# A change to a kernel

A Trainium2 kernel in raw Bass. Each change is traced through the code before it is run; then its result is given, and at the end why.

## The inputs

From the reference program:

~~~python
kernel_name = 'mk_audio_tower_d1_tok_audfeat1024_r4_d98b23'
~~~

The reference program's inputs, by name, type and shape:

~~~text
x: float32 [32, 750, 256]
L0_attn_Wq: float32 [256, 256]
L0_attn_Wk: float32 [256, 256]
L0_attn_Wv: float32 [256, 256]
L0_attn_Wb: float32 [256, 4]
L0_attn_conv_q_w: float32 [256, 4]
L0_attn_conv_k_w: float32 [256, 4]
L0_attn_conv_v_w: float32 [256, 4]
L0_attn_fir_short_w: float32 [4, 64, 3]
L0_attn_fir_long_w: float32 [4, 64, 63]
L0_attn_mlp_w1: float32 [288, 512]
L0_attn_mlp_b1: float32 [512]
L0_attn_mlp_w2: float32 [512, 16]
L0_attn_mlp_b2: float32 [16]
L0_attn_gate_log_temp: float32 [4]
L0_attn_o_norm_w: float32 [64]
L0_attn_Wo: float32 [256, 256]
L0_ffn_proj_w: float32 [6, 256]
L0_ffn_anchors: float32 [6, 6]
L0_ffn_routing_temp: float32 []
L0_ffn_w1: float32 [6, 256, 128]
L0_ffn_w2: float32 [6, 128, 256]
~~~

## The kernel

This version passes the check below. Parts that the changes do not touch are left out, as marked.

~~~python
from contextlib import ExitStack
import concourse.bass as bass
from concourse import mybir
F32 = mybir.dt.float32
ALU = mybir.AluOpType
ACT = mybir.ActivationFunctionType
AX = mybir.AxisListType
P = 128
D = 256
HALF = D // P
SEG, STEP = 256, 2
BLK = 3
T = BLK * P
# ... lines 14 to 19 stand in the diff
NE, DE, ND = 6, 128, 6
SC = 32
NQ = P // SC
QT, KBT, KT, KTOK, VTOK = (n * HALF * T for n in range(5))
RQ = 5 * HALF * T
VBS = RQ + NM
AW = VBS + NM
HF, XNT, FSF = (n * HALF * T for n in range(3))
BW = 3 * HALF * T
class Signal:
    def __init__(self, sem, per, primed=1):
        self.sem, self.per, self.primed = sem, per, primed
    def now(self, it, k=None):
        return self.sem, (it + self.primed) * self.per + (self.per if k is None else k)
    def before(self, it, back=1):
        return self.sem, (it + (self.primed - back + 1)) * self.per
def even_heads_first(blk, h):
    return (h % 2) * (NM // 2) + blk * (NH // 2) + h // 2
def audio_tower(nc, x, w, out):
    NB = x.shape[0]
    NSYS = NB * NM * NQ // P
    with ExitStack() as ctx:
        def sem(name):
            return ctx.enter_context(nc.semaphore(name))
        def banks():
            return [c.enter_context(nc.psum_tensor(f"bank{n}", [P, 512], F32)) for n in range(8)]
        signals = []
        def signal(name, per=1, primed=1):
            signals.append(Signal(sem(name), per, primed))
            return signals[-1]
        dram = {
            "packa": nc.dram_tensor("packa", [NB, P, AW], F32, kind="Internal").ap(),
            "packb": nc.dram_tensor("packb", [NB, P, BW], F32, kind="Internal").ap(),
            "systems": nc.dram_tensor("systems", [NB * NM * NQ, SC, SC], F32, kind="Internal").ap(),
            "fl": nc.dram_tensor("fl", [NB, P, BLK * D], F32, kind="Internal").ap(),
            "taps": nc.dram_tensor("taps", [D, 512], F32, kind="Internal").ap(),
            "toeplitz": nc.dram_tensor("toeplitz", [P, D, TW], F32, kind="Internal").ap(),
        }
        c = ctx
        bank = banks()
        def sb(name, shape):
            return ctx.enter_context(nc.sbuf_tensor(name, shape, F32))
        ident = sb("ident", [P, P])
        upper = sb("upper", [P, 2 * P])
        expanded = ctx.enter_context(nc.semaphore("expanded"))
        shared = dict(expanded=expanded, NB=NB, NSYS=NSYS, dram=dram, bank=bank, ident=ident, upper=upper)
        make_constants(nc, ctx, ident, upper)
# ... lines 67 to 73 stand in the diff
        @block.gpsimd
        def _(pool):
            pool.memset(ident[:, :], 0.0).then_inc(made, 1)
            pool.memset(upper[:, 0:P], 1.0).then_inc(made, 1)
            pool.memset(upper[:, P:], -1.0).then_inc(made, 1)
            pool.wait_ge(made, 3)
            pool.affine_select(out=ident[:, :], in_=ident[:, :], compare_op=ALU.not_equal, fill=1.0,
                               base=0, pattern=[[-1, P]], channel_multiplier=1).then_inc(made, 1)
            pool.affine_select(out=upper[:, 0:P], in_=upper[:, 0:P], compare_op=ALU.is_ge, fill=0.0,
                               base=0, pattern=[[1, P]], channel_multiplier=-1).then_inc(made, 1)
# ... lines 84 to 92 left out
def first_phase(nc, x, w, shared, v_all):
    NB, dram, bank, ident, upper, expanded = (shared[k] for k in ("NB", "dram", "bank", "ident", "upper", "expanded"))
    with ExitStack() as c:
        def sb(name, shape):
            return c.enter_context(nc.sbuf_tensor(name, shape, F32))
        signals = []
        def signal(name, per=1, primed=1):
            signals.append(Signal(c.enter_context(nc.semaphore(name)), per, primed))
            return signals[-1]
        loaded = c.enter_context(nc.semaphore("p1_weights"))
        setup = c.enter_context(nc.semaphore("p1_setup"))
        started = c.enter_context(nc.semaphore("p1_started"))
        wqkv = sb("wqkv", [P, HALF, 3 * D])
        HV = 3 * NH
# ... lines 107 to 115 left out
        pa = [sb(f"pa{s}", [P, AW]) for s in range(2)]
        pb = [sb(f"pb{s}", [P, 2 * HALF * T]) for s in range(2)]
# ... lines 118 to 123 left out
        VT = sb("VT", [P, HALF, T])
# ... lines 125 to 135 left out
        RR = sb("RR", [P, BLK, 2, NH])
# ... lines 137 to 146 left out
        at_stored = signal("at_stored", 16 * NQ)
# ... lines 148 to 199 left out
        with nc.Block() as block:
# ... lines 201 to 211 left out
            def _(sp):
                for n, name in enumerate(("Wq", "Wk", "Wv")):
                    sp.dma_start(wqkv[:, :, n * D:(n + 1) * D],
                                 w[name].rearrange("(a p) n -> p a n", a=HALF)).then_inc(loaded, 16)
                    sp.dma_start(convw[:, n * HALF:(n + 1) * HALF, :],
                                 w[f"conv_{name[1]}_w"].rearrange("(a p) k -> p a k", a=HALF)).then_inc(loaded, 16)
                sp.wait_ge(started, 2)
                sp.dma_start(wb[:, :, 2 * NH:], w["Wb"].rearrange("(a p) n -> p a n", a=HALF)).then_inc(loaded, 16)
                sp.dma_start(firw[:, :, :], w["fir_short_w"].rearrange("(a g) v k -> (g v) a k", a=HALF)).then_inc(loaded, 16)
                sp.dma_start(flw[:, :, :], w["fir_long_w"].rearrange("(a g) v k -> (g v) a k", a=HALF)).then_inc(loaded, 16)
                sp.wait_ge(loaded, 16 * 9)
                sp.wait_ge(setup, 5)
                sp.dma_start(dram["taps"].rearrange("(a p) n -> p a n", a=HALF), flr[:, :, :]).then_inc(loaded, 16)
                sp.wait_ge(loaded, 16 * 10)
            @block.gpsimd
            def _(pool):
                pool.memset(flr[:, :, :], 0.0).then_inc(setup, 1)
                pool.memset(xs[0][:, BLK - 1, :], 0.0).then_inc(setup, 1)
                pool.memset(xs[1][:, BLK - 1, :], 0.0).then_inc(setup, 1)
                pool.wait_ge(loaded, 16 * 9)
                pool.wait_ge(setup, 3)
                for a in range(HALF):
                    pool.tensor_copy(flr[:, a, P - 1:P - 1 + FL], flw[:, a, ::-1]).then_inc(setup, 1)
                pool.wait_ge(setup, 5)
        with nc.Block() as block:
            @block.sync
            def _(sp):
                def load_x(n, s):
                    sp.wait_ge(*attn_ready.before(n, 2))
                    sp.dma_start(xs[s][:, 0:2, :], x[n, 0:2 * SEG, :].rearrange(
                        "(b p two) n -> p b two n", b=2, two=STEP)[:, :, 0, :]).then_inc(x_loaded[s].sem, 16)
                    rows = (x.shape[1] - 2 * SEG) // STEP
                    sp.dma_start(xs[s][0:rows, 2, :], x[n, 2 * SEG:2 * SEG + rows * STEP, :].rearrange(
                        "(p two) n -> p two n", two=STEP)[:, 0, :]).then_inc(x_loaded[s].sem, 16)
                def store_fs(c):
                    sp.wait_ge(*fs_copied.now(c))
                    sp.dma_start(dram["packb"][c][:, FSF:FSF + HALF * T], fsk[:, :]).then_inc(fs_stored.sem, 16)
                def store_h(a, s):
                    sp.wait_ge(*xnT0_copied.now(a))
                    sp.wait_ge(*xnT1_copied.now(a))
                    sp.dma_start(dram["packb"][a][:, 0:2 * HALF * T], pb[s][:, :]).then_inc(h_stored[s].sem, 16)
                def store_pack(c, s):
                    sp.wait_ge(*kbT0_copied.now(c))
                    sp.wait_ge(*kbT1_copied.now(c))
                    sp.dma_start(dram["packa"][c], pa[s][:, :]).then_inc(pack_stored[s].sem, 16)
                def store_systems(c):
                    sp.wait_ge(*at_copied.now(c))
                    sysv = dram["systems"].rearrange("(n m q) j i -> n q j m i", m=NM, q=NQ)
                    for q in range(NQ):
                        sp.dma_start(sysv[c, q], AT[q * SC:(q + 1) * SC, :, q * SC:(q + 1) * SC])\
                            .then_inc(at_stored.sem, 16)
                def expand(c):
                    for k in range(P // NB):
                        p = c * (P // NB) + k
                        sp.dma_start(dram["toeplitz"][p], dram["taps"][:, bass.ds(P - 1 - p, TW)]).then_inc(expanded, 16)
# ... lines 267 to 287 left out
                for s in range(2):
                    sp.wait_ge(*pack_stored[s].before(NB // 2))
                    sp.wait_ge(*h_stored[s].before(NB // 2))
                sp.wait_ge(*fs_stored.before(NB))
                sp.wait_ge(*at_stored.before(NB))
            @block.tensor
            def _(pe):
                def transpose_x(n, s, pair):
                    pe.wait_ge(*x_loaded[s].now(pair))
                    pe.wait_ge(*xnT0_copied.before(n))
                    pe.wait_ge(*xnT1_copied.before(n))
# ... lines 299 to 304 left out
                def scores(n):
                    pe.wait_ge(*xT01_copied.now(n))
                    pe.wait_ge(*xT2_copied.now(n))
                    pe.wait_ge(*h_ready.before(n))
# ... lines 309 to 343 left out
                def head_values(it, s):
                    pe.wait_ge(*sq_ready.now(it))
                    pe.wait_ge(*at_copied.before(it))
# ... lines 347 to 386 left out
                def body(a=None, b=None, c=None, s=0, apair=None):
# ... lines 388 to 397 left out
                    if c is not None:
                        pe.wait_ge(*hvk_ready.now(c))
                        to_tokens(chans(pa[s], KT)).then_inc(ktok_ready.sem, 1)
# ... lines 401 to 437 left out
            def _(act):
# ... lines 439 to 451 left out
                def divide_attn(n, s, pair):
# ... lines 453 to 455 left out
                    act.wait_ge(*h_stored[s].before(pair))
# ... lines 457 to 459 left out
                def copy_xnT(n, s):
                    act.wait_ge(*xnT_ready.now(n, 1))
                    copy(chans(pb[s], XNT)[:, 0, :], bank[1][:, 0:T]).then_inc(xnT0_copied.sem, 1)
                def exp_beta(n):
                    act.wait_ge(*hvk_ready.now(n))
                    act.wait_ge(*beta_step.before(n))
# ... lines 466 to 472 left out
                def silu(it, s, j):
                    dst = (chans(pa[s], QT), chans(pa[s], KT), VT)[j // 2]
                    act.wait_ge(*conv_step.now(it, 6 * (j // 2) + 5 + j % 2))
                    if j == 4:
                        act.wait_ge(*fir_step.before(it))
                        act.wait_ge(*vtok_ready.before(it))
                    act.activation(dst[:, j % 2, :], Y[:, j, :], ACT.Silu).then_inc(silu_done.sem, 1)
                def body(a=None, b=None, c=None, s=0, apair=None, bpair=None):
# ... lines 481 to 488 left out
                    if c is not None:
# ... lines 490 to 492 left out
                        copy(field(pa[s], KTOK)[:, 2 * D:], bank[7][:, 0:D]).then_inc(ktok_copied.sem, 1)
# ... lines 494 to 502 left out
                    if c is not None:
                        act.wait_ge(*kbT_ready.now(c, 1))
                        copy(chans(pa[s], KBT)[:, 0, :], bank[6][:, 0:T]).then_inc(kbT0_copied.sem, 1)
# ... lines 506 to 509 left out
                    if c is not None:
                        act.wait_ge(*fs_ready.now(c))
                        act.wait_ge(*fs_stored.before(c))
                        copy(fsk[:, 0:2 * D], bank[6][:, :])
                        copy(fsk[:, 2 * D:], bank[7][:, 0:D]).then_inc(fs_copied.sem, 1)
                    if b is not None:
                        act.wait_ge(*pack_stored[1 - s].before(bpair))
# ... lines 517 to 519 left out
                        act.wait_ge(*ssq_ready.before(b))
                        for f in range(2):
                            act.activation(SQ[:, 2 * f:2 * f + 2, :].rearrange("p a t -> p (a t)"),
                                           field(pa[1 - s], (QT, KT)[f]), ACT.Square).then_inc(sq_ready.sem, 1)
# ... lines 524 to 530 left out
                with act.Fori(0, NB // 2 - 1) as i:
# ... lines 532 to 536 left out
            def _(dve):
# ... lines 538 to 540 left out
                def find_max(n):
                    dve.wait_ge(*scores_ready.now(n))
                    dve.tensor_reduce(mx[:, :], bank[2][:, 0:T].rearrange("p (b t) -> p b t", b=BLK), AX.X, ALU.max)\
# ... lines 544 to 549 left out
                def norm_stats(n, s):
                    H = toks(pb[s], HF)
# ... lines 552 to 560 left out
                def normalise(n, s):
                    H = toks(pb[s], HF)
# ... lines 563 to 566 left out
                def copy_xnT(n, s):
                    dve.wait_ge(*xnT_ready.now(n, 2))
                    dve.tensor_copy(chans(pb[s], XNT)[:, 1, :], bank[0][:, 0:T]).then_inc(xnT1_copied.sem, 1)
# ... lines 570 to 585 left out
                def scales(it, s):
                    dve.wait_ge(*rr_ready.now(it))
                    dve.wait_ge(*beta_step.now(it, 2))
                    vbs = pa[s][:, VBS:VBS + NM]
# ... lines 590 to 592 left out
                    dve.tensor_copy(pa[s][:, RQ:RQ + NM].rearrange("p (b h) -> p b h", b=BLK), RR[:, :, 0, :])
# ... lines 594 to 597 left out
                def short_fir(it):
                    dve.wait_ge(*silu_done.now(it, 6))
                    dve.wait_ge(*fs_ready.before(it))
# ... lines 601 to 608 left out
                def mask_a(it, part):
                    if part == 0:
                        dve.wait_ge(*at_stored.before(it))
                    m = (4, 2)[part]
                    dve.wait_ge(*at_ready.now(it, part + 1))
                    for odd in range(2):
                        o = odd * NM // 2 + part * 4
                        dve.tensor_tensor(AT[:, o:o + m, :], bank[6 + odd][:, 0:m * P].rearrange("p (m t) -> p m t", m=m),
                                          upper[:, P:].unsqueeze(1).broadcast_to([P, m, P]), ALU.mult).then_inc(at_copied.sem, 1)
                def body(a=None, b=None, c=None, s=0):
                    if a is not None:
                        copy_xT(a)
                    if c is not None:
# ... lines 622 to 625 left out
                        dve.tensor_scalar(RS[:, :].rearrange("p (b v) -> p b v", b=BLK), hvk[:, :, 0:2 * NH], 1e-6, None,
# ... lines 627 to 631 left out
                    if c is not None:
                        dve.wait_ge(*vtok_ready.now(c))
                        dve.tensor_copy(field(pa[s], VTOK)[:, 0:2 * D], bank[6][:, :])
                        dve.tensor_copy(field(pa[s], VTOK)[:, 2 * D:], bank[7][:, 0:D]).then_inc(vtok_copied.sem, 1)
# ... lines 636 to 641 left out
                    if c is not None:
                        dve.wait_ge(*kbT_ready.now(c, 2))
                        dve.tensor_copy(chans(pa[s], KBT)[:, 1, :], bank[7][:, 0:T]).then_inc(kbT1_copied.sem, 1)
# ... lines 645 to 660 left out
                with dve.Fori(0, NB // 2 - 1) as i:
# ... lines 662 to 666 left out
            def _(pool):
# ... lines 668 to 670 left out
                def body(a=None, c=None, s=0):
                    if c is not None:
# ... lines 673 to 677 left out
                        pool.tensor_tensor(KB[:, :, :].rearrange("p b (h d) -> p (b h) d", h=NH),
                                           field(pa[s], KTOK).rearrange("p (m d) -> p m d", d=DH),
                                           kbs[:, :].unsqueeze(2).broadcast_to([P, NM, DH]), ALU.mult).then_inc(kb_ready.sem, 1)
                        pool.wait_ge(*vtok_copied.now(c))
                        for b in range(BLK):
                            keep = pool.tensor_copy(v_all[:, :, c + b * NB], toks(pa[s], VTOK)[:, b, :])
                        keep.then_inc(v_kept.sem, 1)
                    if a is not None:
                        inverse_std(a)
                body(a=0)
                body(a=1)
                with pool.Fori(0, NB // 2 - 1) as i:
                    body(2 * i + 2, 2 * i, 0)
# ... lines 691 to 700 stand in the diff
        signals = []
        def signal(name, per=1, primed=1):
# ... lines 703 to 718 stand in the diff
        systems = dram["systems"].rearrange("(p s) j i -> p s j i", s=NSYS)
        steps = 1 + 2 * (SC - 2)
        with nc.Block() as block:
            @block.sync
            def _(sp):
                sp.wait_ge(expanded, 16 * P)
                with sp.Fori(0, D // CG // 2) as i:
                    for s in range(2):
                        it = i * 2 + s
                        sp.wait_ge(*fl_ready.before(it, 2))
                        sp.dma_start(toep[s][:, :, :], dram["toeplitz"][:, bass.ds(it * CG, CG), :]).then_inc(toep_loaded[s].sem, 16)
            @block.tensor
            def _(pe):
                with pe.Fori(0, D // CG // 2) as i:
                    for s in range(2):
                        it = i * 2 + s
                        pe.wait_ge(*toep_loaded[s].now(i))
                        pe.wait_ge(*fl_copied.before(it, 2))
                        for ch in range(CG):
                            o = (ch % 4) * BLK * NB
                            acc = bank[2 * s + ch // 4]
                            pe.matmul(acc[:, o:o + BLK * NB], toep[s][:, ch, 0:P], v_all[:, it * CG + ch, :],
                                      start=True, stop=False, skip_group_check=True)
                            mm = pe.matmul(acc[0:TW - P, o + NB:o + BLK * NB], toep[s][:, ch, P:], v_all[:, it * CG + ch, 0:(BLK - 1) * NB],
                                           start=False, stop=True, skip_group_check=True)
                            if ch % 4 == 3:
# ... lines 745 to 782 stand in the diff
                        n = SC - 1 - j
                        pr = prod[:, 0:SG * j * n].rearrange("p (s j n) -> p s j n", s=SG, j=j)
                        dve.tensor_tensor(pr, X[:, :, 0:j, j:j + 1].broadcast_to([P, SG, j, n]),
                                          X[:, :, j:j + 1, j + 1:].broadcast_to([P, SG, j, n]), ALU.mult).then_inc(solve_step, 1)
                        done += 1
                        dve.wait_ge(solve_step, done)
# ... lines 789 to 795 stand in the diff
            return c.enter_context(nc.sbuf_tensor(name, shape, F32))
        signals = []
# ... lines 798 to 822 stand in the diff
        ATM = sb("ATM", [P, NM, 2 * P])
        UF = sb("UF", [P, NM, P])
        TL = sb("TL", [P, NM, DH])
        P1 = sb("P1", [P, NM, SC])
        P1B = sb("P1B", [P, NM, DH])
        VB = sb("VB", [P, NM, DH])
        R = sb("R", [P, NH, DH])
        W = sb("W", [P, NH, DH])
        S = sb("S", [P, NH // 2, DH])
        DL = [sb(f"DL{s}", [P, NM, DH]) for s in range(2)]
# ... lines 833 to 839 left out
        GH = sb("GH", [P, MC, T])
        HE = [sb(f"HE{s}", [P, T]) for s in range(2)]
        minus_half = sb("minus_half_q", [P, NM])
        SGT = sb("SGT", [GATE_S, T])
        ST = sb("ST", [P, 4, NM, 6])
        SG = sb("SG", [P, BLK, 4, 2, NH])
# ... lines 846 to 852 left out
        qr, lg, rank, ex, we = (sb(f"e{n}", [P, BLK, NE]) for n in range(5))
        cmp, eqs = (sb(f"c{n}", [P, BLK, NE, NE]) for n in range(2))
# ... lines 855 to 866 left out
        pa_loaded = [signal(f"pa_loaded{s}", 16) for s in range(2)]
        pb_loaded = [signal(f"pb_loaded{s}", 16) for s in range(2)]
        fl_loaded = [signal(f"fl_loaded{s}", 16) for s in range(2)]
        uf_loaded = signal("uf_loaded", 16 * NQ)
# ... lines 871 to 899 left out
        wo_ready, h2_ready = signal("wo_ready"), signal("h2_ready")
        bst_ready, bmv_ready, veps_ready = signal("bst_ready"), signal("bmv_ready"), signal("q_veps_ready")
        rstd_ready = signal("q_rstd_ready")
        y_ready = signal("y_ready", BLK)
        yT_ready, yT0_copied, yT1_copied = signal("yT_ready", 2), signal("yT0_copied"), signal("yT1_copied")
        z_ready, q_ready = signal("z_ready"), signal("q_ready", primed=2)
        route_step = signal("route_step", 9)
        lr_ready, er_ready = signal("q_lr_ready"), signal("er_ready")
        we_step = signal("we_step", 4)
        hid_ready, he_ready = signal("hid_ready", NE), signal("he_ready", NE)
# ... lines 910 to 937 stand in the diff
                act.wait_ge(loaded, 16 * 20)
                act.activation(s12[:, 0:NH], itemp[:, :], ACT.Abs).then_inc(setup_act, 1)
                act.wait_ge(setup_act, 1)
                act.activation(r12[:, 0:NH], s12[:, 0:NH], ACT.Exp, scale=-1.0).then_inc(setup_act, 1)
                act.wait_ge(setup, 1)
                act.activation(r12[:, NH:2 * NH], m12[:, 0:NH], ACT.Ln).then_inc(setup_act, 1)
            @block.vector
            def _(dve):
                dve.wait_ge(setup_act, 2)
                dve.tensor_scalar(m12[:, 0:NH], r12[:, 0:NH], 1.0, None, ALU.add).then_inc(setup, 1)
                dve.tensor_scalar(m12[:, NH:2 * NH], itemp[:, :], 0.0, 1e-4, ALU.max, ALU.add).then_inc(setup, 1)
                dve.wait_ge(setup_act, 3)
                dve.wait_ge(setup, 2)
                dve.tensor_tensor(s12[:, 0:NH], m12[:, NH:2 * NH], r12[:, NH:2 * NH], ALU.add).then_inc(setup, 1)
                dve.wait_ge(setup, 3)
                dve.reciprocal(itemp[:, :], s12[:, 0:NH]).then_inc(setup, 1)
                dve.tensor_scalar(bv[:, 0:1], rclip[:, :], 0.1, None, ALU.max).then_inc(setup, 1)
                dve.wait_ge(setup, 5)
                dve.reciprocal(rclip[:, :], bv[:, 0:1]).then_inc(setup, 1)
                dve.memset(TL[:, :, :], 0.0).then_inc(setup, 1)
                dve.memset(UF[:, :, :], 0.0).then_inc(setup, 1)
                dve.memset(before_e[:, :, :], 0.0).then_inc(setup, 1)
                dve.wait_ge(setup, 9)
                for e in range(1, NE):
                    dve.memset(before_e[:, e, 0:e], 1.0).then_inc(setup, 1)
                dve.tensor_scalar(wo[:, :, :].rearrange("p a n -> p (a n)"), wo[:, :, :].rearrange("p a n -> p (a n)"),
                                  onw[:, 0:1], None, ALU.mult).then_inc(setup, 1)
                dve.memset(minus_half[:, :], -0.5).then_inc(setup, 1)
                dve.wait_ge(setup, 16)
# ... lines 967 to 1005 stand in the diff
                    body(2 * i + 2, 0)
                body(NB - 3, 1)
                store(NB - 3, 1)
                store(NB - 2, 0)
                store(NB - 1, 1)
                sp.wait_ge(*out_stored.before(NB))
            @block.tensor
            def _(pe):
                def head_rows(h):
                    return slice((h % 2) * DH, (h % 2 + 1) * DH)
                def products(n, s, k):
                    kT = chans(pa[s], KT)
                    qkb = pa[s][:, QT:QT + 2 * HALF * T].rearrange("p (f a t) -> p f a t", f=2, a=HALF)
                    if k < 2:
                        pe.wait_ge(*d_ready.before(n))
# ... lines 1021 to 1029 left out
                def merge_a(n):
                    pe.wait_ge(loaded, 1)
                    pe.wait_ge(*tdiag_ready.now(n))
                    for m in range(NM):
                        for f in (0, 2 * SC):
                            mm = pe.matmul(bank[f // DH][f + SC:f + 2 * SC, m * SC:(m + 1) * SC],
                                           ATM[f:f + SC, m, P + f + SC:P + f + 2 * SC], TL[f:f + SC, m, 0:SC],
                                           start=True, stop=True, skip_group_check=True)
                    mm.then_inc(p1_ready.sem, 1)
                def merge_b(n):
                    pe.wait_ge(loaded, 1)
                    pe.wait_ge(*p1_copied.now(n))
                    for m in range(NM):
                        for f in (0, 2 * SC):
                            u22 = UF[f + SC:f + 2 * SC, m, f + SC:f + 2 * SC]
                            mm = pe.matmul(bank[f // DH][f:f + SC, m * SC:(m + 1) * SC],
                                           P1[f + SC:f + 2 * SC, m, :], u22, start=True, stop=True, skip_group_check=True)
                            if f == 0:
                                mm = pe.matmul(bank[0][SC:2 * SC, m * SC:(m + 1) * SC], u22, P1[SC:2 * SC, m, :],
                                               start=True, stop=True, skip_group_check=True)
                    mm.then_inc(u12_ready.sem, 1)
                def merge_c(n):
                    pe.wait_ge(loaded, 1)
# ... lines 1053 to 1057 left out
                def merge_d(n):
                    pe.wait_ge(loaded, 1)
                    pe.wait_ge(*p1b_copied.now(n))
                    for m in range(NM):
                        mm = pe.matmul(bank[m // 6][0:DH, (m % 6) * DH:(m % 6 + 1) * DH],
                                       P1B[DH:P, m, :], UF[DH:P, m, DH:P], start=True, stop=True, skip_group_check=True)
                    mm.then_inc(u12b_ready.sem, 1)
                def kb_state(n, s, b):
                    kbT = chans(pa[s], KBT)
# ... lines 1067 to 1069 left out
                    for h in range(NH):
# ... lines 1071 to 1073 left out
                def q_state(n, s, b):
                    qT = chans(pa[s], QT)
                    cols = slice(b * P, (b + 1) * P)
                    pe.wait_ge(*r_copied.now(n, b))
                    for h in range(NH):
# ... lines 1079 to 1081 left out
                def updates(n, b, e=None, k=None):
# ... lines 1083 to 1086 left out
                    for h in range(NH):
                        mm = pe.matmul(bank[2][:, h * DH:(h + 1) * DH], UF[:, even_heads_first(b, h), :],
                                       R[:, h, :] if b else VB[:, h, :], start=True, stop=True)
                    mm.then_inc(w_ready.sem, 1)
                def state_update(n, s, b, e=None, k=None):
                    ktok = toks(pa[s], KTOK)
# ... lines 1093 to 1095 left out
                    for h in range(NH):
# ... lines 1097 to 1099 left out
                def outputs(n, b):
# ... lines 1101 to 1103 left out
                    for h in range(NH):
# ... lines 1105 to 1108 left out
                def transpose_stats(it):
                    pe.wait_ge(*std_ready.now(it))
                    pe.wait_ge(*q_ready.before(it))
                    for b in range(BLK):
                        mm = pe.transpose(bank[3][0:GATE_S, b * P:(b + 1) * P],
                                          SG[:, b, :, :, :].rearrange("p r m h -> p (r m h)"), ident[:, :])
                    mm.then_inc(sgT_ready.sem, 1)
                def gate_x(s, m):
                    for a in range(HALF):
                        pe.matmul(mlp_bank[m][:, 0:T], w1g[:, a, m * P:(m + 1) * P], chans(pb[s], XNT)[:, a, :], start=(a == 0), stop=False)
                def gate_s(m):
                    pe.matmul(mlp_bank[m][:, 0:T], w1s[:, m * P:(m + 1) * P], SGT[:, :], start=False, stop=True)\
                        .then_inc(mlp_ready.sem, 1)
                def gate_out(it):
                    pe.wait_ge(*g1_ready.now(it))
                    for b in range(BLK):
                        for m in range(MC):
                            mm = pe.matmul(bank[5][:, b * 4 * NH:(b + 1) * 4 * NH], GH[:, m, b * P:(b + 1) * P], w2g[:, m, :],
                                           start=(m == 0), stop=(m == MC - 1))
                    mm.then_inc(logits_ready.sem, 1)
                def transpose_mixture(it, s):
                    pe.wait_ge(*on_ready.now(it))
                    for a in range(HALF):
                        for b in range(BLK):
                            m = b * NH + a * 2
# ... lines 1134 to 1136 left out
                def project_out(it):
                    pe.wait_ge(*onT0_copied.now(it))
                    pe.wait_ge(*onT1_copied.now(it))
                    for b in range(BLK):
                        for a in range(HALF):
                            mm = pe.matmul((bank[5], bank[3])[b // 2][:, (b % 2) * D:(b % 2 + 1) * D], ONT[:, a, b * P:(b + 1) * P],
                                           wo[:, a, :], start=(a == 0), stop=(a == HALF - 1))
# ... lines 1144 to 1151 left out
                def route(e):
                    pe.wait_ge(*yT0_copied.now(e))
                    pe.wait_ge(*yT1_copied.now(e))
                    for b in range(BLK):
                        for a in range(HALF):
                            mm = pe.matmul(bank[3][:, b * NE:(b + 1) * NE], YT[:, a, b * P:(b + 1) * P], router[:, a, :],
                                           start=(a == 0), stop=(a == HALF - 1))
                    mm.then_inc(z_ready.sem, 1)
                def hidden(e, k, n=None, b=None):
# ... lines 1161 to 1164 left out
                    else:
                        pe.wait_ge(*he_ready.before(e))
                    for a in range(HALF):
                        mm = pe.matmul(bank[6][:, 0:T], w1e[:, a, k, :], YT[:, a, :], start=(a == 0), stop=(a == HALF - 1))
                    mm.then_inc(hid_ready.sem, 1)
                def expert_out(e, k, n=None, b=None):
# ... lines 1171 to 1175 left out
                    else:
                        pe.wait_ge(*acc_done.before(e))
                    for b in range(BLK):
                        mm = pe.matmul(expert_bank(b), HE[k % 2][:, b * P:(b + 1) * P], w2e[:, k, :], start=True, stop=True)
                    mm.then_inc(eo_ready.sem, 1)
                def body(n=None, it=None, e=None, s=0, npair=None, ipair=None):
                    o = 1 - s
                    if n is not None:
                        pe.wait_ge(*pa_loaded[o].now(npair))
# ... lines 1185 to 1199 left out
                    if it is not None:
                        pe.wait_ge(*pb_loaded[s].now(ipair))
# ... lines 1202 to 1265 left out
            def _(act):
# ... lines 1267 to 1270 left out
                def copy_update(n, b):
                    act.wait_ge(*w_ready.now(n, b + 1))
                    if b == 0:
                        act.wait_ge(*o_ready.before(n))
# ... lines 1275 to 1277 left out
                def gelu_gate(it, m):
                    act.wait_ge(*mlp_ready.now(it, m + 1))
                    act.activation(GH[:, m, :], mlp_bank[m][:, 0:T], ACT.Gelu, bias=b1g[:, m:m + 1]).then_inc(g1_ready.sem, 1)
                def gelu_expert(e, k):
# ... lines 1282 to 1284 left out
                    else:
                        act.wait_ge(*eo_ready.before(e))
                    act.activation(HE[k % 2][:, :], bank[6][:, 0:T], ACT.Gelu_apprx_tanh).then_inc(he_ready.sem, 1)
                def body(n=None, it=None, e=None, s=0):
                    if e is not None:
                        act.wait_ge(*yT_ready.now(e, 1))
                        act.wait_ge(*hid_ready.before(e))
# ... lines 1292 to 1302 left out
                    if it is not None:
                        act.wait_ge(*sgT_ready.now(it))
                        copy(SGT[:, :], bank[3][0:GATE_S, 0:T]).then_inc(sgT_copied.sem, 1)
                    if n is not None:
                        act.wait_ge(*p1_ready.now(n))
                        copy(P1[SC:2 * SC, :, :], blocks(0, slice(SC, 2 * SC), SC))
                        copy(P1[3 * SC:P, :, :], blocks(1, slice(3 * SC, P), SC)).then_inc(p1_copied.sem, 1)
# ... lines 1310 to 1313 left out
                    if n is not None:
# ... lines 1315 to 1317 left out
                        copy(UF[2 * SC:3 * SC, :, 3 * SC:P], blocks(1, slice(2 * SC, 3 * SC), SC)).then_inc(u12_copied.sem, 1)
                    if it is not None:
                        gelu_gate(it, 3)
                    if n is not None:
# ... lines 1322 to 1326 left out
                        copy(UF[0:DH, 6:NM, DH:P], blocks(1, slice(0, DH), DH)).then_inc(u12b_copied.sem, 1)
# ... lines 1328 to 1360 left out
            def _(dve):
                def mask(n, k):
                    e = (k % 2) * (NM // 2) + (k // 2) * 2
                    dve.wait_ge(*qk_ready.now(n, k + 1))
                    dve.tensor_tensor(ATM[:, e:e + 2, :], bank[k % 2][:, :].rearrange("p (m c) -> p m c", m=2),
                                      upper[:, :].unsqueeze(1).broadcast_to([P, 2, 2 * P]), ALU.mult).then_inc(masked.sem, 1)
                def transpose_diagonals(n):
                    dve.wait_ge(*uf_loaded.now(n))
                    dve.wait_ge(*p1b_copied.before(n))
                    dve.transpose(TL[0:SC, :, 0:SC], UF[0:SC, :, 0:SC])
                    dve.transpose(TL[SC:2 * SC, :, SC:2 * SC], UF[SC:2 * SC, :, SC:2 * SC])
                    dve.transpose(TL[2 * SC:3 * SC, :, 0:SC], UF[2 * SC:3 * SC, :, 2 * SC:3 * SC]).then_inc(tdiag_ready.sem, 1)
                def input_stats(n, s, pair):
                    dve.wait_ge(*pb_loaded[s].now(pair))
                    dve.wait_ge(*fl_loaded[s].now(pair))
# ... lines 1376 to 1400 left out
                def branch_statistics(n, s):
# ... lines 1402 to 1406 left out
                    dve.wait_ge(*sgT_ready.before(n))
# ... lines 1408 to 1420 left out
                def gate_logits(it):
                    dve.wait_ge(*logits_ready.now(it))
                    dve.tensor_tensor(L[:, :, :].rearrange("p (b h) r -> p b (h r)", b=BLK),
                                      bank[5][:, 0:BLK * 4 * NH].rearrange("p (b n) -> p b n", b=BLK),
                                      b2g[:, :].unsqueeze(1).broadcast_to([P, BLK, 4 * NH]), ALU.add).then_inc(gate_step.sem, 1)
# ... lines 1426 to 1430 left out
                    dve.tensor_reduce(m12[:, :], L[:, :, :], AX.X, ALU.max).then_inc(gate_step.sem, 1)
# ... lines 1432 to 1434 left out
                def gate_weights(it):
                    dve.wait_ge(*wexp_ready.now(it))
                    dve.tensor_reduce(s12[:, :], WT[:, :, :], AX.X, ALU.add).then_inc(wt_step.sem, 1)
# ... lines 1438 to 1451 left out
                def mean_squares(it):
                    dve.wait_ge(*sq_ready.now(it))
                    dve.tensor_reduce(s12[:, :], ta[:, :].rearrange("p (m d) -> p m d", d=DH), AX.X, ALU.add).then_inc(ss_ready.sem, 1)
# ... lines 1455 to 1460 left out
                def residual(it, s):
# ... lines 1462 to 1464 left out
                    dve.wait_ge(*out_stored.before(it, 2))
# ... lines 1466 to 1471 left out
                    dve.wait_ge(setup, 1)
# ... lines 1473 to 1483 left out
                def routing_logits(e):
                    dve.wait_ge(*q_ready.now(e))
                    dve.tensor_tensor(cmp[:, :, :, :], qr[:, :, :].unsqueeze(2).broadcast_to([P, BLK, NE, ND]),
                                      anchors[:, :, :].unsqueeze(1).broadcast_to([P, BLK, NE, ND]), ALU.mult).then_inc(route_step.sem, 1)
                    dve.wait_ge(*route_step.now(e, 1))
                    dve.tensor_reduce(lg[:, :, :], cmp[:, :, :, :], AX.X, ALU.add).then_inc(route_step.sem, 1)
                    dve.wait_ge(*route_step.now(e, 2))
                    dve.tensor_scalar(we[:, :, :], lg[:, :, :], -float(ND), 0.5, ALU.add, ALU.mult).then_inc(route_step.sem, 1)
                    dve.wait_ge(*route_step.now(e, 3))
                    dve.tensor_scalar(lg[:, :, :], we[:, :, :], rclip[:, 0:1], None, ALU.mult).then_inc(route_step.sem, 1)
# ... lines 1494 to 1498 left out
                    dve.tensor_reduce(me[:, :], lg[:, :, :], AX.X, ALU.max).then_inc(route_step.sem, 1)
# ... lines 1500 to 1507 left out
                    dve.tensor_reduce(we[:, :, :], cmp[:, :, :, :], AX.X, ALU.add).then_inc(route_step.sem, 1)
                    dve.wait_ge(*route_step.now(e, 8))
                    dve.tensor_scalar(lg[:, :, :], we[:, :, :], 1.5, None, ALU.is_lt).then_inc(route_step.sem, 1)
                def routing_weights(e):
# ... lines 1512 to 1515 left out
                    dve.tensor_reduce(se[:, :], ex[:, :, :], AX.X, ALU.add).then_inc(we_step.sem, 1)
# ... lines 1517 to 1608 left out
            def _(pool):
                def body(n=None, it=None, e=None, s=0, npair=None):
                    o = 1 - s
                    if n is not None:
                        pool.wait_ge(*pa_loaded[o].now(npair))
                        pool.wait_ge(*r_copied.before(n))
# ... lines 1615 to 1637 left out
def kernel(**inputs):
# ... lines 1639 to 1644 left out
    def give(name):
# ... lines 1646 to 1648 left out
        return nc.dram_tensor(f"in_{name}_dram", a.shape, _mybir.dt.from_np(a.dtype), kind="ExternalInput").ap()
# ... lines 1650 to 1656 left out
~~~

## The check

Each version is built for the chip and then run in the instruction-level simulator with its race detector on. The run must end, and the outputs must be finite and agree with the reference within bounds. A version can fail by a data race, a semaphore race, a deadlock, NaN or inf, wrong values, a read of memory that it has not written, or a refusal by the build. The simulator fills memory that was never written with NaN and refuses most reads of bytes that still belong to an earlier tile.

## Change 1, to the kernel above

~~~diff
--- before.py
+++ after.py
@@ -14,6 +14,7 @@
 NH, DH = 4, 64
 NM = BLK * NH
 CK, FS, FL = 4, 3, 63
+MC = 2 * D // P
 TW = P + FL - 1
 GATE_S = 8 * NH
 MLP = 2 * D
@@ -67,7 +68,7 @@
         with nc.sbuf_tensor("v_all", [P, D, BLK * NB], F32) as v_all:
             first_phase(nc, x, w, shared, v_all)
             second_phase(nc, shared, v_all)
-        third_phase(nc, w, out, shared)
+        third_phase(nc, w, out, shared, third_phase_weights(nc, ctx))
 def make_constants(nc, ctx, ident, upper):
     made = ctx.enter_context(nc.semaphore("made"))
     with nc.Block() as block:
@@ -691,10 +692,49 @@
                     body(2 * i + 3, 2 * i + 1, 1)
                 body(c=NB - 2, s=0)
                 body(c=NB - 1, s=1)
+def third_phase_weights(nc, ctx):
+    def sb(name, shape):
+        return ctx.enter_context(nc.sbuf_tensor(name, shape, F32))
+    w1g = sb("w1g", [P, HALF, MLP])
+    w1s = sb("w1s", [GATE_S, MLP])
+    b1g = sb("b1g", [P, MC])
+    w2g = sb("w2g", [P, MC, 4 * NH])
+    b2g = sb("b2g", [P, 4 * NH])
+    wo = sb("wo", [P, HALF, D])
+    onw = sb("onw", [P, 1])
+    router = sb("router", [P, HALF, NE])
+    anchors = sb("anchors", [P, NE, ND])
+    rclip = sb("rclip", [P, 1])
+    w1e = sb("w1e", [P, HALF, NE, DE])
+    w2e = sb("w2e", [P, NE, D])
+    itemp = sb("itemp", [P, NH])
+    loaded = ctx.enter_context(nc.semaphore("p3_weights"))
+    return dict(w1g=w1g, w1s=w1s, b1g=b1g, w2g=w2g, b2g=b2g, wo=wo, onw=onw, router=router, anchors=anchors,
+                rclip=rclip, w1e=w1e, w2e=w2e, itemp=itemp, loaded=loaded)
+def load_third_phase_weights(nc, sp, w, tail):
+    def load(dst, src):
+        sp.dma_start(dst, src).then_inc(tail["loaded"], 16)
+    load(tail["w1g"][:, :, :], w["mlp_w1"][0:D].rearrange("(a p) n -> p a n", a=HALF))
+    load(tail["w1s"][:, :], w["mlp_w1"][D:])
+    load(tail["w2g"][:, :, :], w["mlp_w2"].rearrange("(m p) n -> p m n", m=MC))
+    load(tail["wo"][:, :, :], w["Wo"].rearrange("(a p) n -> p a n", a=HALF))
+    for e in range(NE):
+        load(tail["w1e"][:, :, e, :], w["ffn_w1"][e].rearrange("(a p) n -> p a n", a=HALF))
+    load(tail["w2e"][:, :, :], w["ffn_w2"].rearrange("e p n -> p e n"))
+    load(tail["b2g"][:, :], w["mlp_b2"].partition_broadcast(P))
+    load(tail["anchors"][:, :, :].rearrange("p e d -> p (e d)"), w["ffn_anchors"].rearrange("e d -> (e d)").partition_broadcast(P))
+    load(tail["rclip"][:, :], w["ffn_routing_temp"].partition_broadcast(P))
+    load(tail["itemp"][:, :], w["gate_log_temp"].partition_broadcast(P))
+    for half in range(2):
+        load(tail["onw"][half * DH:(half + 1) * DH, :], w["o_norm_w"].unsqueeze(1))
+    with nc.allow_non_contiguous_dma(reason="a few columns, once"):
+        load(tail["b1g"][:, :], w["mlp_b1"].rearrange("(m p) -> p m", m=MC))
+        for a in range(HALF):
+            load(tail["router"][:, a, :], w["ffn_proj_w"][:, a * P:(a + 1) * P].rearrange("e p -> p e"))
 def second_phase(nc, shared, v_all):
     NB, NSYS, dram, bank, expanded = (shared[k] for k in ("NB", "NSYS", "dram", "bank", "expanded"))
     CG = 8
-    SG = 6 if NSYS % 6 == 0 else NSYS
+    SG = 3
     with ExitStack() as c:
         def sb(name, shape):
             return c.enter_context(nc.sbuf_tensor(name, shape, F32))
@@ -703,16 +743,17 @@
             signals.append(Signal(c.enter_context(nc.semaphore(name)), per, primed))
             return signals[-1]
         toep = [sb(f"toep{s}", [P, CG, TW]) for s in range(2)]
-        X = sb("X", [P, SG, SC, SC])
-        GC = 64
+        Xs = [sb(f"X{s}", [P, SG, SC, SC]) for s in range(2)]
+        GC = D // 2
         GI = GC // CG
-        stage = [sb(f"stage{s}", [P, BLK * NB, GC]) for s in range(2)]
-        fl_stored = [signal(f"fl_stored{s}", 16 * BLK) for s in range(2)]
+        stage = [sb("stage", [P, BLK * NB, GC]),
+                 v_all[:, 0:GC, :].rearrange("p c n -> p (c n)").rearrange("p (n c) -> p n c", c=GC)]
+        fl_stored = c.enter_context(nc.semaphore("fl_stored"))
         prod = sb("prod", [P, SG * (SC // 2) * (SC // 2 - 1)])
         toep_loaded = [signal(f"toep_loaded{s}", 16) for s in range(2)]
         fl_ready = signal("fl_ready", 2, primed=2)
         fl_copied = signal("fl_copied", 2, primed=2)
-        sys_loaded = c.enter_context(nc.semaphore("sys_loaded"))
+        sys_loaded = [c.enter_context(nc.semaphore(f"sys_loaded{s}")) for s in range(2)]
         sys_stored = c.enter_context(nc.semaphore("sys_stored"))
         solve_step = c.enter_context(nc.semaphore("solve_step"))
         prime(nc, signals)
@@ -745,38 +786,38 @@
                                 mm.then_inc(fl_ready.sem, 1)
             @block.scalar
             def _(act):
-                with act.Fori(0, D // GC // 2) as i:
-                    for g in range(2):
-                        act.wait_ge(*fl_stored[g].before(i))
-                        for j in range(GI):
-                            it = (i * 2 + g) * GI + j
+                for g in range(2):
+                    with act.Fori(0, GI // 2) as j:
+                        for s in range(2):
+                            it = g * GI + j * 2 + s
                             for half in range(2):
                                 act.wait_ge(*fl_ready.now(it, half + 1))
-                                c0 = j * CG + half * 4
-                                act.activation(stage[g][:, :, c0:c0 + 4].rearrange("p n c -> p c n"),
-                                               bank[2 * (j % 2) + half][:, 0:4 * BLK * NB].rearrange("p (c n) -> p c n", c=4), ACT.Copy)\
+                                act.activation(stage[g][:, :, bass.ds((j * 2 + s) * CG + half * 4, 4)].rearrange("p n c -> p c n"),
+                                               bank[2 * s + half][:, 0:4 * BLK * NB].rearrange("p (c n) -> p c n", c=4), ACT.Copy)\
                                     .then_inc(fl_copied.sem, 1)
-                        act.wait_ge(*fl_copied.now((i * 2 + g) * GI + GI - 1))
-                        for b in range(BLK):
-                            act.dma_start(dram["fl"][:, :, bass.ds(b * D + (i * 2 + g) * GC, GC)].rearrange("n p c -> p n c"),
-                                          stage[g][:, b * NB:(b + 1) * NB, :]).then_inc(fl_stored[g].sem, 16)
-                for g in range(2):
-                    act.wait_ge(*fl_stored[g].before(D // GC // 2))
+                    act.wait_ge(*fl_copied.now((g + 1) * GI - 1))
+                    for b in range(BLK):
+                        act.dma_start(dram["fl"][:, :, b * D + g * GC:b * D + (g + 1) * GC].rearrange("n p c -> p n c"),
+                                      stage[g][:, b * NB:(b + 1) * NB, :]).then_inc(fl_stored, 16)
+                act.wait_ge(fl_stored, 16 * BLK * 2)
             @block.gpsimd
             def _(pool):
-                for g in range(NSYS // SG):
-                    pool.wait_ge(solve_step, steps * g)
+                groups = NSYS // SG
+                for g in range(groups + 1):
+                    if g < groups:
+                        if g >= 2:
+                            pool.wait_ge(sys_stored, 16 * (g - 1))
+                        pool.dma_start(Xs[g % 2][:, :, :, :], systems[:, g * SG:(g + 1) * SG]).then_inc(sys_loaded[g % 2], 16)
                     if g:
-                        pool.wait_ge(sys_stored, 16 * g)
-                    pool.dma_start(X[:, :, :, :], systems[:, g * SG:(g + 1) * SG]).then_inc(sys_loaded, 16)
-                    pool.wait_ge(solve_step, steps * (g + 1))
-                    pool.dma_start(systems[:, g * SG:(g + 1) * SG], X[:, :, :, :]).then_inc(sys_stored, 16)
-                pool.wait_ge(sys_stored, 16 * (NSYS // SG))
+                        pool.wait_ge(solve_step, steps * g)
+                        pool.dma_start(systems[:, (g - 1) * SG:g * SG], Xs[(g - 1) % 2][:, :, :, :]).then_inc(sys_stored, 16)
+                pool.wait_ge(sys_stored, 16 * groups)
             @block.vector
             def _(dve):
                 for g in range(NSYS // SG):
+                    X = Xs[g % 2]
                     done = steps * g + 1
-                    dve.wait_ge(sys_loaded, 16 * (g + 1))
+                    dve.wait_ge(sys_loaded[g % 2], 16 * (g // 2 + 1))
                     dve.memset(X[:, :, :, :].rearrange("p s j i -> p s (j i)")[:, :, ::SC + 1], 1.0).then_inc(solve_step, 1)
                     dve.wait_ge(solve_step, done)
                     for j in range(1, SC - 1):
@@ -789,7 +830,7 @@
                         dve.tensor_tensor(X[:, :, 0:j, j + 1:], X[:, :, 0:j, j + 1:], pr, ALU.add).then_inc(solve_step, 1)
                         done += 1
                         dve.wait_ge(solve_step, done)
-def third_phase(nc, w, out, shared):
+def third_phase(nc, w, out, shared, tail):
     NB, dram, bank, ident, upper = (shared[k] for k in ("NB", "dram", "bank", "ident", "upper"))
     with ExitStack() as c:
         def sb(name, shape):
@@ -798,25 +839,12 @@
         def signal(name, per=1, primed=1):
             signals.append(Signal(c.enter_context(nc.semaphore(name)), per, primed))
             return signals[-1]
-        loaded = c.enter_context(nc.semaphore("p3_weights"))
+        loaded = tail["loaded"]
         setup = c.enter_context(nc.semaphore("p3_setup"))
         setup_act = c.enter_context(nc.semaphore("p3_setup_act"))
-        MC = MLP // P
-        w1g = sb("w1g", [P, HALF, MLP])
-        w1s = sb("w1s", [GATE_S, MLP])
-        b1g = sb("b1g", [P, MC])
-        w2g = sb("w2g", [P, MC, 4 * NH])
-        b2g = sb("b2g", [P, 4 * NH])
-        wo = sb("wo", [P, HALF, D])
-        onw = sb("onw", [P, 1])
-        router = sb("router", [P, HALF, NE])
-        anchors = sb("anchors", [P, NE, ND])
         before_e = sb("before_e", [P, NE, NE])
-        rclip = sb("rclip", [P, 1])
-        w1e = sb("w1e", [P, HALF, NE, DE])
-        w2e = sb("w2e", [P, NE, D])
-        temp = sb("temp", [P, 4, NH])
-        itemp = sb("itemp", [P, NH])
+        w1g, w1s, b1g, w2g, b2g, wo, onw, router, anchors, rclip, w1e, w2e, itemp = (
+            tail[n] for n in ("w1g", "w1s", "b1g", "w2g", "b2g", "wo", "onw", "router", "anchors", "rclip", "w1e", "w2e", "itemp"))
         pa = [sb(f"qa{s}", [P, AW]) for s in range(2)]
         pb = [sb(f"qb{s}", [P, BW]) for s in range(2)]
         fl = [sb(f"fl{s}", [P, HALF * T]) for s in range(2)]
@@ -910,28 +938,27 @@
         eo_ready = signal("eo_ready", NE)
         acc_done = signal("acc_done", NE * BLK)
         prime(nc, signals)
+        sysv = dram["systems"].rearrange("(n m q) j i -> n q j m i", m=NM, q=NQ)
+        def load_u(sp, n):
+            for q in range(NQ):
+                sp.dma_start(UF[q * SC:(q + 1) * SC, :, q * SC:(q + 1) * SC], sysv[n, q]).then_inc(uf_loaded.sem, 16)
+        def load_a(sp, n, s):
+            sp.dma_start(pa[s][:, :], dram["packa"][n]).then_inc(pa_loaded[s].sem, 16)
+        def load_fl(sp, n, s):
+            sp.dma_start(fl[s][:, :], dram["fl"][n]).then_inc(fl_loaded[s].sem, 16)
+        def load_b(sp, n, s):
+            sp.dma_start(pb[s][:, :], dram["packb"][n]).then_inc(pb_loaded[s].sem, 16)
         with nc.Block() as block:
             @block.sync
             def _(sp):
-                def load(dst, src):
-                    sp.dma_start(dst, src).then_inc(loaded, 16)
-                load(w1g[:, :, :], w["mlp_w1"][0:D].rearrange("(a p) n -> p a n", a=HALF))
-                load(w1s[:, :], w["mlp_w1"][D:])
-                load(w2g[:, :, :], w["mlp_w2"].rearrange("(m p) n -> p m n", m=MC))
-                load(wo[:, :, :], w["Wo"].rearrange("(a p) n -> p a n", a=HALF))
-                for e in range(NE):
-                    load(w1e[:, :, e, :], w["ffn_w1"][e].rearrange("(a p) n -> p a n", a=HALF))
-                load(w2e[:, :, :], w["ffn_w2"].rearrange("e p n -> p e n"))
-                load(b2g[:, :], w["mlp_b2"].partition_broadcast(P))
-                load(anchors[:, :, :].rearrange("p e d -> p (e d)"), w["ffn_anchors"].rearrange("e d -> (e d)").partition_broadcast(P))
-                load(rclip[:, :], w["ffn_routing_temp"].partition_broadcast(P))
-                load(itemp[:, :], w["gate_log_temp"].partition_broadcast(P))
-                for half in range(2):
-                    load(onw[half * DH:(half + 1) * DH, :], w["o_norm_w"].unsqueeze(1))
-                with nc.allow_non_contiguous_dma(reason="a few columns, once"):
-                    load(b1g[:, :], w["mlp_b1"].rearrange("(m p) -> p m", m=MC))
-                    for a in range(HALF):
-                        load(router[:, a, :], w["ffn_proj_w"][:, a * P:(a + 1) * P].rearrange("e p -> p e"))
+                load_third_phase_weights(nc, sp, w, tail)
+                load_a(sp, 0, 0)
+                sp.wait_ge(setup, 8)
+                load_u(sp, 0)
+                for s in range(2):
+                    load_b(sp, s, s)
+                    load_fl(sp, s, s)
+                load_a(sp, 1, 1)
                 sp.wait_ge(loaded, 16 * 20)
             @block.scalar
             def _(act):
@@ -967,39 +994,23 @@
         with nc.Block() as block:
             @block.sync
             def _(sp):
-                sysv = dram["systems"].rearrange("(n m q) j i -> n q j m i", m=NM, q=NQ)
-                def load_u(n):
-                    for q in range(NQ):
-                        sp.dma_start(UF[q * SC:(q + 1) * SC, :, q * SC:(q + 1) * SC], sysv[n, q]).then_inc(uf_loaded.sem, 16)
-                def load_a(n, s):
-                    sp.dma_start(pa[s][:, :], dram["packa"][n]).then_inc(pa_loaded[s].sem, 16)
-                def load_fl(n, s):
-                    sp.dma_start(fl[s][:, :], dram["fl"][n]).then_inc(fl_loaded[s].sem, 16)
-                def load_b(n, s):
-                    sp.dma_start(pb[s][:, :], dram["packb"][n]).then_inc(pb_loaded[s].sem, 16)
                 def store(e, s):
                     sp.wait_ge(*acc_done.now(e))
                     sp.dma_start(out[e].rearrange("(b p) n -> p b n", b=BLK), HA[s][:, :, :]).then_inc(out_stored.sem, 16)
                 def body(it, s, stores=True):
                     n = it + 2
                     sp.wait_ge(*vw_ready.now(it))
-                    load_a(n, s)
+                    load_a(sp, n, s)
                     sp.wait_ge(*mix_step.now(it, 2))
-                    load_fl(n, s)
+                    load_fl(sp, n, s)
                     sp.wait_ge(*w_ready.now(it + 1))
-                    load_u(n)
+                    load_u(sp, n)
                     sp.wait_ge(*h2_ready.now(it))
-                    load_b(n, s)
+                    load_b(sp, n, s)
                     if stores:
                         store(it - 1, 1 - s)
-                load_a(0, 0)
-                load_u(0)
-                for s in range(2):
-                    load_b(s, s)
-                    load_fl(s, s)
-                load_a(1, 1)
                 sp.wait_ge(*w_ready.now(0))
-                load_u(1)
+                load_u(sp, 1)
                 body(0, 0, False)
                 with sp.Fori(0, NB // 2 - 2) as i:
                     body(2 * i + 1, 1)
~~~

### Trace

1. Hunks in order.
 - `MC = 2 * D // P` = 4 becomes global; `third_phase` takes a dict of weights.
 - `third_phase_weights` allocates 13 tiles and the semaphore `p3_weights` in `ctx`; `load_third_phase_weights` holds the loads.
 - `second_phase`: `SG = 3`, two tiles `Xs`, `GC` = 128, `stage[1]` a view of `v_all`, `fl_stored` a plain semaphore, `sys_loaded` split in two.
 - The ACT loop over `fl` becomes two outer trips with `Fori(0, 8)` inside; Pool's solve loads run one group ahead; DVE selects `Xs[g % 2]`.
 - `third_phase`: `temp` goes; the loads of `pa`, `UF`, `pb`, `fl` move to the setup block after `sp.wait_ge(setup, 8)`.

2. Allocation. Does the new `ctx` placement keep the weights live during phases 1 and 2? The argument is evaluated after the `with ... v_all` body has closed, so the tiles share memory only with phase 3, as their old copies did. `temp` is one tile fewer. All 13 names unpacked from `tail` are keys of the returned dict. In phase 2, `stage` was 2·3·NB·64·4 bytes and is 3·NB·128·4, equal; `X` was at most 6 systems for an even count and is now 2·3; `prod` shrinks or stays. No growth on those sums.

3. System count. NSYS = NB·12·4/128 = 3·NB/8. The partition view needs NB a multiple of 8, so NSYS is a multiple of 3, and `SG = 3` leaves no remainder. `prod` holds 3·16·15 = 720; the largest j·n with j + n = 31 is 15·16 = 240 per system, so it fits exactly.

4. Aliasing of `stage[1]`. It covers channels 0 to 127 of `v_all`: 128·3NB elements, contiguous per partition, re-cut to [3NB, 128]. Can ACT overwrite a channel that TensorE still has to read? The first write belongs to g = 1, j = 0, s = 0, so it = 16, behind `act.wait_ge(*fl_ready.now(it, half + 1))`: (16+2)·2+1 = 37. Priming gives 4 and its 0 to 15 give 32, so 37 is the first half of it 16. The Trainium skill states that matmuls start and complete in program order, so every matmul of its 0 to 15, the readers of channels 0 to 127, is complete. From it 16 TensorE reads channels 128 to 255 only. Disjoint and ordered. The producer, Pool's `v_kept` copies, belongs to the previous phase's block.

5. ACT trips by hand. Trip g = 0, j = 0, s = 0: it = 0, channels 0:4 and 4:8, banks 0 and 1. j = 3, s = 1: it = 7, offset 56, banks 2 and 3. j = 7, s = 1: it = 15, offset 120 with half 1 at 124:128, in bounds. TensorE writes `bank[2 * s + ch // 4]` with s = it mod 2, and 16 is even, so the parity agrees in g = 1. Before storing, ACT waits `fl_copied.now(15)` = (15+2)·2+2 = 36 = 4 + 32 copies, exact; g = 1 waits 68 = 4 + 64.

 `fl_stored` now gets 48 and 48 with one wait for 96, the sum of all six DMAs, so no partial mix meets it. Does the lost wait `fl_stored[g].before(i)` matter? Each stage buffer is filled only once, so there is no refill to protect. The last wait keeps `v_all` and `stage` alive until the stores have read them. Output columns b·256 + g·128 to +128 cover `fl`.

6. Does TensorE stall behind the ACT change? It waits `fl_copied.before(it, 2)`, met by copies of it − 2, and those need only `fl_ready` of it − 2. The DMA issue between groups waits on copies only. No cycle.

7. Pool and DVE. g = 0: load 0 into `Xs[0]`. g = 1: load 1 into `Xs[1]`, then wait solve_step 61, store 0. g = 2: wait sys_stored 16, where only store 0 has been issued, load 2 into `Xs[0]`, wait 122, store 1. At trip g, stores 0 to g − 2 are issued and the wait is 16(g − 1), their full sum. At g = groups no load is issued; the last store goes out and 16·groups is awaited. Could two loads in flight fill one count? Loads g and g + 2 share `sys_loaded[g % 2]`, and g + 2 follows store g, which follows the solve that waited for load g; DVE's threshold 16(g//2 + 1) is therefore exact. One solve gives 1 + 2·30 = 61 increments = `steps`. DVE waits for its last add before the next group touches `prod`. Load g and store g − 1 touch different system ranges. With one group, the trips are load, then store.

8. Weight count: w1g, w1s, w2g, wo are 4, w1e 6, w2e 1, b2g/anchors/rclip/itemp 4, onw 2, b1g 1, router 2: 20. The wait on 16·20 agrees.

9. Early `load_u`. Is `setup` 8 the clearing of UF? Increments in order: m12 two, s12, itemp, bv, rclip (6), TL (7), UF (8), before_e (9). The skill calls VectorE's queue strict FIFO, and all increments come from that engine, so 8 includes the UF memset. The diagonal loads land after zeroing; no other setup line shown writes UF, `pa`, `pb` or `fl`.

 Deadlock? SP issues all 20 weight loads before waiting; ACT needs 320 on `loaded`, DVE needs ACT's counts 2 and 3, and DVE reaches 8 without any later SP action. It closes.

10. Moved loads crossing the block's end. `pa_loaded`, `pb_loaded`, `fl_loaded`, `uf_loaded` are allocated and primed ahead of both blocks, and consumers in the second block still wait, for example `dve.wait_ge(*uf_loaded.now(n))`. `load_u(sp, 1)` stays behind `w_ready.now(0)`, so the second UF load does not meet the first. The sources `packa`, `packb` and `systems` were awaited at the end of phase 1 and by `sys_stored`, and `fl` by the 96. The body of `prime` is left out; the two plain semaphores are used like the earlier `sys_stored`, from zero.

11. Weighing. The riskiest new access is ACT's write into `v_all` through `stage[1]`; `fl_ready.now(16, 1)` with in-order matmuls closes it. The next is the early UF load, closed by `setup` 8. No fault was found; what remains is how the builder takes the dynamic slice of a reshaped view and lines not printed. The forecast is a pass.

Verdict before the run: it passes the check (chance of passing: 87 in 100).

### Result

The version passed the check.

## Why change 1 passed

A near version failed with a semaphore race:

~~~text
SemaphoreRace: DVE (I-2484) waits for semaphore $167 sys_loaded >= 16, which can be met by Pool (I-2466) (incremented it to 16) and also by Pool (I-2467) (incremented it to 32): on hardware the wait may pass after either.
~~~

From that version to this one:

~~~diff
--- before.py
+++ after.py
@@ -754,5 +754,5 @@
         fl_ready = signal("fl_ready", 2, primed=2)
         fl_copied = signal("fl_copied", 2, primed=2)
-        sys_loaded = c.enter_context(nc.semaphore("sys_loaded"))
+        sys_loaded = [c.enter_context(nc.semaphore(f"sys_loaded{s}")) for s in range(2)]
         sys_stored = c.enter_context(nc.semaphore("sys_stored"))
         solve_step = c.enter_context(nc.semaphore("solve_step"))
@@ -808,5 +808,5 @@
                         if g >= 2:
                             pool.wait_ge(sys_stored, 16 * (g - 1))
-                        pool.dma_start(Xs[g % 2][:, :, :, :], systems[:, g * SG:(g + 1) * SG]).then_inc(sys_loaded, 16)
+                        pool.dma_start(Xs[g % 2][:, :, :, :], systems[:, g * SG:(g + 1) * SG]).then_inc(sys_loaded[g % 2], 16)
                     if g:
                         pool.wait_ge(solve_step, steps * g)
@@ -818,5 +818,5 @@
                     X = Xs[g % 2]
                     done = steps * g + 1
-                    dve.wait_ge(sys_loaded, 16 * (g + 1))
+                    dve.wait_ge(sys_loaded[g % 2], 16 * (g // 2 + 1))
                     dve.memset(X[:, :, :, :].rearrange("p s j i -> p s (j i)")[:, :, ::SC + 1], 1.0).then_inc(solve_step, 1)
                     dve.wait_ge(solve_step, done)
~~~

The solve group was the place most easily broken. Pool now runs one group ahead: at g = 0 it loads `Xs[0]`, and at g = 1 it loads `Xs[1]` before any wait on `solve_step`, so two loads are in flight together. DVE must know which one landed.

The near version counted both on one `sys_loaded`. Its message says that DVE's wait for 16 can be met by Pool's I-2466, which raised it to 16, or by I-2467, which raised it to 32. The two are likely the loads of groups 0 and 1. The rule comes from the message, and the DMA page of the Trainium skill states it too: in-flight DMAs sharing a semaphore can fill each other's count, so where a wait counts only one of them, each in-flight slot needs its own.

Here `then_inc(sys_loaded[g % 2], 16)` and `dve.wait_ge(sys_loaded[g % 2], 16 * (g // 2 + 1))` give each slot its own count. Within a slot, load g + 2 waits `sys_stored` for 16(g + 1), so store g is complete, and that store follows the solve which waited for load g. Only one load per semaphore is then in flight. The kernel before the change kept one semaphore safe because the next load waited for the previous store.

On a chip. No chip run of this version is shown, and a pass in the simulator leaves that open.

The trace in hindsight. The forecast was right; step 7 decided it by asking "Could two loads in flight fill one count?" and closing it with `sys_loaded[g % 2]`.
Step 1 is false in "the loads of `pa`, `UF`, `pb`, `fl` move to the setup block after `sp.wait_ge(setup, 8)`": `load_a(sp, 0, 0)` is issued before that wait.
Step 10 is false in "the two plain semaphores": three new ones start from zero, `fl_stored` and two `sys_loaded`.
The counts 37, 36 and 68, 96, 61, 320 and `setup` 8 hold.
Step 10 leaned on `prime`, whose body is left out. The pass settles for the simulator the doubt about the dynamic slice of the reshaped `v_all` view.

To carry over. When a change puts a second DMA load in flight before the first has landed, and a wait counts only one of them, check that each slot has its own semaphore and that a slot's next load is ordered after the wait on its previous one or after that previous load's completion.
